# A change to a kernel

A Trainium2 kernel in raw Bass for eight cores. Each change is traced through the code before it is run; then its result is given, and at the end why.

## The inputs

The reference program's inputs, by name, type and shape, before any split over the cores:

~~~text
L0_attn_x: float32 [4, 2048, 2048]
L0_attn_Wkv_d: float32 [512, 2048]
L0_attn_bkv_d: float32 [512]
L0_attn_Wq_d: float32 [512, 2048]
L0_attn_bq_d: float32 [512]
L0_attn_Wk_u: float32 [1024, 512]
L0_attn_bk_u: float32 [1024]
L0_attn_Wq_u: float32 [1024, 512]
L0_attn_bq_u: float32 [1024]
L0_attn_Wv_u: float32 [2048, 512]
L0_attn_bv_u: float32 [2048]
L0_attn_Wrk: float32 [1024, 2048]
L0_attn_brk: float32 [1024]
L0_attn_Wrq: float32 [1024, 512]
L0_attn_brq: float32 [1024]
L0_attn_Wo: float32 [2048, 2048]
L0_attn_bo: float32 [2048]
L0_ffn_norm_w: float32 [2048]
L0_ffn_gate_w: float32 [16, 2048]
L0_ffn_gate_b: float32 [16]
L0_ffn_w1: float32 [16, 4096, 2048]
L0_ffn_b1: float32 [16, 4096]
L0_ffn_w2: float32 [16, 2048, 2048]
L0_ffn_b2: float32 [16, 2048]
~~~

## The kernel

This version passes the check below. Parts that the changes do not touch are left out, as marked.

~~~python
import contextlib
import math
import numpy as np
import concourse.bass as bass
import concourse.mybir as mybir
from concourse.bass_utils import run_bass_kernel_spmd
F32 = mybir.dt.float32
BF16 = mybir.dt.bfloat16
I32 = mybir.dt.int32
U32 = mybir.dt.uint32
AF = mybir.ActivationFunctionType
ALU = mybir.AluOpType
AX = mybir.AxisListType
B, S, E = 4, 2048, 2048
H, LAT, D, R = 16, 512, 128, 64
NEXP, II = 16, 2048
TOK = 1024
# ... lines 18 to 22 left out
CAP = TOK
NROW = NEXP * CAP
SKIP = 131072.0
NTILE = 32 + NEXP - 1
# ... lines 27 to 41 left out
KB = 1024
SEG_A = SBUF_BASE
SEG_B1 = SEG_A + 4 * KB
SEG_B2 = SEG_B1 + 64 * KB
SEG_C = SEG_B2 + 64 * KB
SEG_D = SEG_C + 16 * KB
SEG_E = SEG_D + 32 * KB
# ... lines 49 to 53 left out
def host_prep(inp):
    f32 = np.float32
    T = lambda a: np.ascontiguousarray(np.asarray(a, dtype=f32).T)
# ... lines 57 to 59 left out
    out["wku"] = _slab_pack(T(inp["L0_attn_Wk_u"]), 16, 64)
    out["wqu"] = _slab_pack(T(inp["L0_attn_Wq_u"]), 16, 64)
    out["wrk"] = _slab_pack(T(inp["L0_attn_Wrk"]), 16, 64)
# ... lines 63 to 69 stand in the diff
    out["bku"] = np.ascontiguousarray(np.tile(A("L0_attn_bk_u").reshape(16, 64).T, (2, 1)))
    out["bqu"] = np.ascontiguousarray(A("L0_attn_bq_u").reshape(16, 64).T)
    out["brk"] = np.ascontiguousarray(np.tile(A("L0_attn_brk").reshape(16, 64).T, (2, 1)))
    brq = np.zeros((128, 16), f32)
    brq[64:] = A("L0_attn_brq").reshape(16, 64).T
    out["brq"] = brq
    out["bvu"] = A("L0_attn_bv_u").reshape(1, 2048)
    out["bo"] = A("L0_attn_bo").reshape(1, 2048)
    out["normw"] = A("L0_ffn_norm_w").reshape(1, 2048)
    out["gateb"] = A("L0_ffn_gate_b").reshape(1, 16)
    out["gatew"] = _slab_pack(T(inp["L0_ffn_gate_w"]), 1, 16)
# ... lines 81 to 87 stand in the diff
        w1s[e] = w1p[e].T.reshape(16, 128, 2, 8, 256).transpose(3, 1, 0, 2, 4)
    out["w1s"] = w1s.reshape(16 * 8 * 128, 8192)
    out["b1r"] = np.ascontiguousarray(
        np.asarray(inp["L0_ffn_b1"], dtype=f32)[:, perm].reshape(16, 2, 8, 256).transpose(0, 2, 1, 3)
        .reshape(16, 4096))
# ... lines 93 to 102 left out
    rc = np.concatenate([NROW - CAP * np.arange(16), np.arange(16), tile, tile // 2, tile % 2,
                         128 * np.arange(8)]).astype(f32)
    p = np.arange(128)
    out["rc"] = np.concatenate([np.tile(rc, (128, 1)), p[:, None],
# ... lines 107 to 134 left out
    def up(self):
        self.n += 1
        return self.n
SEM_NAMES = (
# ... lines 139 to 141 left out
    "wh_ld0", "wh_ld1", "p3_ps", "p3_ev", "rp_ps", "rp_done", "qst1", "qst2",
    "wvu_ld", "bvu_ld", "qt_ld0", "qt_ld1", "v_ps", "v_ev", "sc_ps", "nms_rdy", "dd_rdy", "c1_rdy", "ex_rdy",
    "dg_rdy", "tr_ps", "tr_evd", "tr_eva", "pv_ps", "pv_ev", "at_st0", "at_st1",
    "wo_ld0", "wo_ld1", "wo_ld2", "wo_ld3", "bo_ld", "nw_ld", "attw_ld", "x1_ld0", "x1_ld1",
# ... lines 146 to 152 stand in the diff
    "y_ev", "ys_st0", "ys_st1", "ys_st2", "ys_st3", "ys_st4", "ys_st5", "ys_st6", "ys_st7",
    "yk_ld0", "yk_ld1", "acc_ld0", "acc_ld1", "x1r_ld0", "x1r_ld1", "cb_done",
# ... lines 155 to 157 left out
def build_program():
    nc = bass.Bass("TRN2", target_bir_lowering=False)
    gi = lambda name, shape: nc.dram_tensor(name, list(shape), F32, kind="ExternalInput").ap()
    d = {}
    d["xk"] = gi("xk", (SF, E))
    d["cosk"] = nc.dram_tensor("cosk", [128, SF], BF16, kind="ExternalInput").ap()
    d["sink"] = nc.dram_tensor("sink", [128, SF], BF16, kind="ExternalInput").ap()
    for n, shp in [
# ... lines 166 to 172 stand in the diff
                   ("gateb", (1, 16)), ("gatew", (1, 128, 16, 16)),
                   ("b1r", (16, 4096)), ("b2", (16, 2048)),
# ... lines 175 to 180 stand in the diff
    x1D = nc.dram_tensor("x1_scr", [TOK, E], F32, kind="Internal").ap()
    accD = nc.dram_tensor("acc_scr", [TOK, E], F32, kind="Internal").ap()
    tokD = nc.dram_tensor("tok_scr", [NROW + 128, E], BF16, kind="Internal").ap()
    yD = nc.dram_tensor("y_scr", [NTILE * 128, E], F32, kind="Internal").ap()
    attnD = nc.dram_tensor("attn_scr", [2, 128, 16, 512], BF16, kind="Internal").ap()
    qTD = nc.dram_tensor("qt_scr", [16, 128, TOK], BF16, kind="Internal").ap()
    qTDs = nc.dram_tensor("qts_scr", [16, 128, TOK], BF16, kind="Internal").ap()
    psum = nc.alloc_psum_tensor([128, 4096], F32)
    bank = lambda i: psum[:, i * 512:(i + 1) * 512]
    bank_bf = lambda i: psum[:, i * 512:(i + 1) * 512].bitcast(BF16)
    def sb(name, shape, dtype, offset):
        nbytes = int(np.prod(shape[1:])) * mybir.dt.size(dtype)
        assert SBUF_BASE <= offset and offset + nbytes <= SBUF_TOP, (name, offset, nbytes)
        return nc.alloc_sbuf_tensor_at(name, shape=shape, dtype=dtype, offset=offset)
    ident = sb("identb", [128, 128], BF16, SEG_A)
    ident32 = sb("ident32", [128, 128], F32, SEG_A + 256)
    gatew_sb = sb("gatew", [128, 16 * 16], F32, SEG_A + 1280)
    gateb_b = sb("gatebb", [128, 16], F32, SEG_A + 2304)
    stat = sb("stat", [128, 384], F32, SEG_A + 2432)
# ... lines 200 to 229 left out
    qThs = [sb(f"qThs{i}", [128, TOK], BF16, SEG_B1 + 4 * KB + i * 2 * KB) for i in range(2)]
    wvu_sb = sb("wvu", [128, 4 * 2048], BF16, SEG_B1 + 32 * KB)
    v4 = sb("v4", [128, 16 * 512], BF16, SEG_B1 + 48 * KB)
    probsT = [sb("probsT0", [128, 16 * 512], BF16, SEG_D),
              sb("probsT1", [128, 16 * 512], BF16, SEG_B1 + 8 * KB)]
    probs = [sb(f"probs{i}", [128, SF], BF16, SEG_D + 16 * KB + i * 4 * KB) for i in range(2)]
    bvu_b = sb("bvub", [128, 2048], F32, SEG_D + 24 * KB)
# ... lines 237 to 253 stand in the diff
    Mb = sb("Mb", [128, 128], BF16, SEG_R + 512)
    sidx = sb("sidx", [128, 32], I32, SEG_R + 768)
    gk = sb("gk", [128, 32], F32, SEG_R + 896)
    GT32 = stat[0:16, 256:384]
    lowb = sb("lowb", [128, 256], BF16, SEG_E + 26 * KB)
    cmpb = sb("cmpb", [128, 256], BF16, SEG_E + 26 * KB + 512)
    eqb = sb("eqb", [128, 256], BF16, SEG_E + 27 * KB)
    cnt = sb("cnt", [128, 16], F32, SEG_R + 1024)
# ... lines 262 to 283 stand in the diff
    actT = sb("actT", [128, MT * 2048], BF16, SEG_D)
    xr = [sb(f"xr{i}", [128, E], BF16, (SEG_E if i < 2 else SEG_D + 8 * KB) + i * 4 * KB) for i in range(4)]
    afs = [sb(f"afs{i}", [128, 256], F32, SEG_D + 24 * KB + i * KB) for i in range(2)]
    ufs = [sb(f"ufs{i}", [128, 256], F32, SEG_D + 26 * KB + i * KB) for i in range(2)]
    actb = [sb(f"actb{i}", [128, 256], BF16, SEG_D + 28 * KB + i * 512) for i in range(3)]
    yb_at = ([SEG_E + (18 + 2 * i) * KB for i in range(4)] +
             [SEG_C + 12 * KB, SEG_C + 14 * KB, SEG_D + 12 * KB, SEG_D + 14 * KB])
# ... lines 291 to 302 left out
    N_P3 = 96
    N_QT = 128
    def pe_program(e, sm):
# ... lines 306 to 343 left out
        def swapped(g):
            ro = 0 if g % 6 in (1, 3) else 64
            e.wait_ge(sm["p3_ev"], g + 1)
            if g >= 2:
                e.wait_ge(sm["rp_done"], g - 1)
# ... lines 349 to 353 left out
        for h in range(16):
            sl = h % 2
            e.wait_ge(sm[f"wh_ld{sl}"], 64 * (h // 2 + 1))
            for pair in range(2):
# ... lines 358 to 360 left out
                if g >= 3:
                    e.wait_ge(sm["p3_ev"], g - 2)
# ... lines 363 to 385 left out
            for tc in range(2):
                g = 6 * h + 4 + tc
                e.wait_ge(sm["p3_ev"], g - 3)
# ... lines 389 to 427 left out
        def weighted_values(k):
# ... lines 429 to 437 left out
            mm.then_inc(sm["pv_ps"], 1)
        e.wait_ge(sm["p3_ev"], N_P3)
        e.wait_ge(sm["rp_done"], N_P3)
# ... lines 441 to 460 left out
        def p5_rest(i):
            e.wait_ge(sm["t_rdy"], i + 1)
            if i > 0:
                e.wait_ge(sm["acc_rdy"], 4 * i)
            for g in range(4):
                tb = 4 + g % 2
                if g >= 2:
# ... lines 468 to 474 stand in the diff
                mm = e.matmul(bank(6)[:, 0:16], t32T[:, kc * 128:(kc + 1) * 128],
                              gatew_sb[:, kc * 16:(kc + 1) * 16], start=(kc == 0), stop=(kc == 15))
# ... lines 477 to 484 left out
            e.transpose(bank(4)[0:16, 0:128], gates[:, 16 * i:16 * i + 16], ident32[:, :]).then_inc(sm["gt_ps"], 1)
            e.wait_ge(sm["gt_ev"], i + 1)
            e.wait_ge(sm["sidx_rdy"], i + 1)
            for eo in range(4):
                e.matmul(bank(4 + eo), GT32, b2sb[0:16, eo * 512:(eo + 1) * 512],
                         start=True, stop=True).then_inc(sm["b2_ps"], 1)
        e.wait_ge(sm["pv_ev"], 32)
        e.wait_ge(sm["c_sp"], CSP_ALL)
        e.wait_ge(sm["c_pool"], 32)
# ... lines 494 to 507 stand in the diff
                p5_rest(i - 1)
        p5_rest(7)
        e.wait_ge(sm["acc_rdy"], 32)
# ... lines 511 to 513 left out
        mm.then_inc(sm["cnt_ps"], 1)
# ... lines 515 to 542 left out
        e.wait_ge(sm["b1_rdy"], 4)
# ... lines 544 to 588 left out
    def dve_program(e, sm):
        dv, seq = sm["dv"], Count()
        def stats(src):
            for bc in range(4):
                ins = e.bn_stats(out=stat[:, 2 + 6 * bc:8 + 6 * bc], in_=src[:, bc * 512:(bc + 1) * 512])
            ins.then_inc(dv, 1)
            e.wait_ge(dv, seq.up())
            return e.bn_aggr(out=stat[:, 0:2], in_=stat[:, 2:26])
        e.memset(epsb[:, :], EPS).then_inc(sm["c_eps"], 1)
        for kt in range(16):
            p = kt % 2
            e.wait_ge(sm[f"x_ld{p}"], 16 * (kt // 2 + 1))
            stats(xw[p]).then_inc(sm["bn_rdy"], 1)
# ... lines 602 to 604 left out
            e.tensor_scalar(out=xnb[p][:, :], in0=xw[p][:, :], scalar1=stat[:, 0:1],
                            scalar2=stat[:, 27 + 2 * p:28 + 2 * p],
                            op0=ALU.subtract, op1=ALU.mult).then_inc(sm["xn_rdy"], 1)
# ... lines 608 to 619 left out
        def rope_a(g):
# ... lines 621 to 624 left out
            if g >= 2:
                e.wait_ge(sm["rp_done"], g - 1)
            e.wait_ge(sm["p3_ev"], g + 1)
# ... lines 628 to 632 left out
        def rope_b(g, mul_done):
# ... lines 634 to 637 left out
            dst = (krs[g % 3][64:128, :] if r >= 4 else
                   kT[half, h * SF + r * 512: h * SF + (r + 1) * 512])
            e.tensor_add(dst, cosb[g % 2][half, :], rotb[g % 2][half, :]).then_inc(sm["rp_done"], 1)
# ... lines 641 to 676 left out
        def evacuate(n):
            k = n // 4
            if n % 4 == 0 and k >= 2:
                e.wait_ge(sm["pv_ps"], k - 1)
# ... lines 681 to 684 left out
        for hg in range(4):
            if hg > 0:
                e.wait_ge(sm["pv_ps"], 8 * hg)
            for kt in range(16):
                e.wait_ge(sm["v_ps"], hg * 16 + kt + 1)
                e.scalar_tensor_tensor(out=v4[:, kt * 512:(kt + 1) * 512], in0=bank(7), scalar=1.0,
                                       in1=bvu_b[:, hg * 512:(hg + 1) * 512],
                                       op0=ALU.mult, op1=ALU.add).then_inc(sm["v_ev"], 1)
            for j in range(32):
# ... lines 694 to 697 left out
                half_max(n, 1)
                if j > 0:
# ... lines 700 to 744 stand in the diff
            other = lg.unsqueeze(1).to_broadcast([128, 16, 16])
            own = lg.unsqueeze(2).to_broadcast([128, 16, 16])
# ... lines 747 to 750 left out
            e.tensor_mul(eqb[:, :], eqb[:, :], lowb[:, :]).then_inc(dv, 1)
            e.wait_ge(dv, seq.up())
            e.tensor_add(cmpb[:, :], cmpb[:, :], eqb[:, :]).then_inc(dv, 1)
# ... lines 754 to 764 stand in the diff
            e.reduce_sum(out=stat[:, 160:161], in_=eg, axis=AX.X).then_inc(dv, 1)
            e.wait_ge(dv, seq.up())
# ... lines 767 to 772 stand in the diff
            e.tensor_tensor(out=w, in0=rc[:, 0:16], in1=posw[:, 16 * i:16 * i + 16],
                            op=ALU.subtract).then_inc(dv, 1)
            e.wait_ge(dv, seq.up())
            e.tensor_mul(w, w, M).then_inc(dv, 1)
            e.wait_ge(dv, seq.up())
            v8 = stat[:, 32:40]
            e.max(out=v8, in_=w).then_inc(dv, 1)
# ... lines 780 to 804 stand in the diff
        b3 = lambda ap, n_, w_: ap.unsqueeze(1).to_broadcast([128, n_, w_])
        b2 = lambda ap, n_, w_: ap.unsqueeze(2).to_broadcast([128, n_, w_])
        as3 = lambda t, w_: t.rearrange("p (a b) -> p a b", b=w_)
        r_e, r_s, r_half, r_par, r_i = (rc[:, 16:32], rc[:, 32:80], rc[:, 80:128], rc[:, 128:176],
                                        rc[:, 176:184])
        pcol, kmod = rc[:, 184:185], rc[:, 185:186]
# ... lines 811 to 828 left out
        for dst, src in ((ps, pe), (ss, se)):
            e.tensor_mul(as3(sq1[:, 0:256], 16), as3(lowb[:, :], 16), b3(src, 16, 16)).then_inc(dv, 1)
            e.wait_ge(dv, seq.up())
            e.reduce_sum(out=dst, in_=as3(sq1[:, 0:256], 16), axis=AX.X).then_inc(dv, 1)
# ... lines 833 to 844 left out
        e.tensor_tensor(out=both(off)[1], in0=pe, in1=both(lo)[1], op=ALU.subtract).then_inc(dv, 1)
        e.wait_ge(dv, seq.up())
        e.tensor_scalar(out=both(off)[1], in0=both(off)[1], scalar1=2.0, scalar2=None, op0=ALU.mult)
        e.tensor_scalar(out=unit, in0=r_s, scalar1=pairs, scalar2=None, op0=ALU.subtract).then_inc(dv, 1)
# ... lines 849 to 858 left out
        e.tensor_mul(oh[:, :], sq1[:, :], sq2[:, :]).then_inc(dv, 1)
        e.wait_ge(dv, seq.up())
        for dst, src in ((es, re), (ns, rn), (offs, off)):
            e.tensor_mul(as3(sq1[:, :], 32), as3(oh[:, :], 32), b3(src, 48, 32)).then_inc(dv, 1)
            e.wait_ge(dv, seq.up())
            e.reduce_sum(out=dst, in_=as3(sq1[:, :], 32), axis=AX.X).then_inc(dv, 1)
# ... lines 865 to 878 left out
        e.scalar_tensor_tensor(out=xif, in0=row, scalar=-float(NROW), in1=ok, op0=ALU.add,
                               op1=ALU.mult).then_inc(dv, 1)
# ... lines 881 to 890 left out
        for r_, tab, n_ in ((r1, idx1, 8), (r2, idx2, 4)):
            e.scalar_tensor_tensor(out=r_, in0=r_, scalar=-SKIP, in1=val, op0=ALU.add,
                                   op1=ALU.mult).then_inc(dv, 1)
# ... lines 894 to 897 left out
        ins.then_inc(sm["tab_rdy"], 1)
        e.wait_ge(sm["tab_rdy"], 1)
        def result_rows():
# ... lines 901 to 903 left out
            e.tensor_scalar(out=first, in0=ps, scalar1=256.0, scalar2=None, op0=ALU.mult).then_inc(dv, 1)
# ... lines 905 to 907 left out
            e.scalar_tensor_tensor(out=yd, in0=ya, scalar=128.0, in1=in_pairs, op0=ALU.mult,
                                   op1=ALU.subtract).then_inc(dv, 1)
# ... lines 910 to 924 left out
            e.tensor_mul(posw[:, :], posw[:, :], Mb[:, :]).then_inc(dv, 1)
# ... lines 926 to 933 left out
            for k in range(4):
# ... lines 935 to 937 left out
                e.tensor_mul(hit, hit, as3(gates[:, :], 16)).then_inc(dv, 1)
# ... lines 939 to 943 left out
            ins.then_inc(sm["yk_rdy"], 1)
            e.wait_ge(sm["yk_rdy"], 1)
# ... lines 946 to 955 left out
        def product(a):
# ... lines 957 to 960 left out
            e.scalar_tensor_tensor(out=actb[a % 3][:, :], in0=ufs[a % 2][:, :], scalar=1.0,
                                   in1=afs[a % 2][:, :], op0=ALU.add,
                                   op1=ALU.mult).then_inc(sm["act_rdy"], 1)
        e.wait_ge(sm["acc_st"], 128)
# ... lines 965 to 987 left out
        for i in range(8):
            ip = i % 2
            e.wait_ge(sm[f"acc_ld{ip}"], 16 * (i // 2 + 1))
            e.wait_ge(sm[f"yk_ld{ip}"], 64 * (i // 2 + 1))
            for k in range(4):
                e.scalar_tensor_tensor(out=accr[ip][:, :], in0=yk[ip][k][:, :],
                                       scalar=gk[:, 4 * i + k:4 * i + k + 1], in1=accr[ip][:, :],
                                       op0=ALU.mult, op1=ALU.add).then_inc(sm["cb_done"], 1)
                e.wait_ge(sm["cb_done"], 4 * i + k + 1)
            stats(accr[ip]).then_inc(sm["st7_rdy"], 1)
            e.wait_ge(sm["rs7_rdy"], i + 1)
            e.tensor_scalar(out=accr[ip][:, :], in0=accr[ip][:, :], scalar1=stat[:, 0:1],
                            scalar2=stat[:, 27:28], op0=ALU.subtract, op1=ALU.mult).then_inc(dv, 1)
            e.wait_ge(dv, seq.up())
            e.wait_ge(sm[f"x1r_ld{ip}"], 16 * (i // 2 + 1))
            e.tensor_add(x1r[ip][:, :], x1r[ip][:, :], accr[ip][:, :]).then_inc(sm["o_rdy"], 1)
    def act_program(e, sm):
        ac, seq = sm["ac"], Count()
        def rsqrt(dst, src):
            e.activation(out=dst, in_=src, func=AF.Ln, bias=epsb[:, 0:1]).then_inc(ac, 1)
            e.wait_ge(ac, seq.up())
            return e.activation(out=dst, in_=dst, func=AF.Exp, scale=-0.5)
# ... lines 1010 to 1016 left out
        for kt in range(16):
            p = kt % 2
            e.wait_ge(sm["bn_rdy"], kt + 1)
            rsqrt(stat[:, 27 + 2 * p:28 + 2 * p], stat[:, 1:2]).then_inc(sm["rs_rdy"], 1)
# ... lines 1021 to 1024 left out
        for g in range(N_P3):
# ... lines 1026 to 1028 left out
            if g >= 3:
                e.wait_ge(sm["rp_done"], g - 2)
# ... lines 1031 to 1033 left out
            dst, bias = ((krs[g % 3][0:64, :], bqu_sb[0:64, h:h + 1]) if r >= 4 else
# ... lines 1035 to 1038 left out
            e.activation(out=krs[g % 3][ro:ro + 64, :], in_=bank(g % 4)[ro:ro + 64, :], func=AF.Identity,
                         bias=rope_bias[ro:ro + 64, h:h + 1]).then_inc(sm["p3_ev"], 1)
        def evacuate(n):
            k = n // 4
            if n % 4 == 0 and k >= 2:
                e.wait_ge(sm["pv_ps"], k - 1)
# ... lines 1045 to 1049 left out
        def values_out(k):
            e.wait_ge(sm["pv_ps"], k + 1)
            if k >= 2:
                e.wait_ge(sm[f"at_st{k % 2}"], 16 * (k // 2))
            e.copy(out=strip[k % 2][:, :], in_=bank(6)).then_inc(sm["pv_ev"], 1)
        def exponentials(n, half):
# ... lines 1056 to 1059 left out
            e.activation(out=probs[par][:, half * 1024:half * 1024 + 1024],
                         in_=psum[:, half * 1024:half * 1024 + 1024], func=AF.Exp,
                         bias=stat[:, sc + 2 + half:sc + 3 + half], scale=SCALE,
                         accum_out=stat[:, sc + 6 + half:sc + 7 + half]).then_inc(sm["ex_rdy"], 1)
        for n in range(N_QT):
# ... lines 1065 to 1071 left out
                evacuate(n - 1)
            if j % 4 == 1 and j > 1:
                values_out(n // 4 - 1)
# ... lines 1075 to 1095 stand in the diff
            e.copy(out=xT3[:, t * 16:t * 16 + 8, :],
                   in_=bank_bf(6)[:, 0:1024]).then_inc(sm["xt_evA"], 1)
        def act_tile(a, t, q):
            e.wait_ge(sm["at_ps"], a + 1)
            e.copy(out=actT[:, t * 2048 + q * 256: t * 2048 + q * 256 + 256],
                   in_=bank_bf(4 + a % 2)[:, 0:256]).then_inc(sm["at_ev"], 1)
        e.wait_ge(sm["acc_st"], 128)
# ... lines 1103 to 1130 left out
        for i in range(8):
            e.wait_ge(sm["st7_rdy"], i + 1)
            rsqrt(stat[:, 27:28], stat[:, 1:2]).then_inc(sm["rs7_rdy"], 1)
    def pool_program(e, sm):
# ... lines 1135 to 1154 left out
        for h in range(16):
# ... lines 1156 to 1159 left out
            for tc in range(2):
                g = 6 * h + 4 + tc
                rp = g % 3
                cols = slice(tc * 512, (tc + 1) * 512)
                st = sm[f"qst{rp}"]
                e.wait_ge(sm["rp_done"], g + 1)
                e.dma_start(out=qTD[h, :, cols], in_=krs[rp][:, :]).then_inc(st, 16)
                e.dma_start(out=qTDs[h, 0:64, cols], in_=krs[rp][64:128, :]).then_inc(st, 16)
# ... lines 1168 to 1173 stand in the diff
        for r in range(32):
# ... lines 1175 to 1196 stand in the diff
            for part in range(3):
                e.tensor_copy(out=b1h[:, :], in_=b1f[:, :]).then_inc(pl, 1)
                e.wait_ge(pl, pseq.up())
                e.tensor_scalar(out=b1g[:, :], in0=b1h[:, :], scalar1=third[0:48, part:part + 1],
                                scalar2=None, op0=ALU.mult).then_inc(pl, 1)
                e.wait_ge(pl, pseq.up())
                e.tensor_add(b1s[0:48, cols], b1s[0:48, cols], b1g[:, :]).then_inc(pl, 1)
                if part < 2:
                    e.tensor_sub(b1f[:, :], b1f[:, :], b1h[:, :]).then_inc(pl, 1)
# ... lines 1206 to 1211 stand in the diff
        e.reg_mov(last2, 16 * 4 * 128 - 1)
        row_of = lambda tab, c: bass.IndirectOffsetOnAxis(ap=tab[:, c:c + 1].bitcast(U32), axis=0)
        def weight_loads(rnd):
            k, q = ROUNDS[rnd]
            for i, c in enumerate(LEADS[k]):
# ... lines 1217 to 1225 left out
        def gather_tokens(z):
            c = SEQ[z][2]
            if z >= 4:
                e.wait_ge(sm["xt_psA"], z - 3)
                e.wait_ge(sm["xt_psD"], z - 3)
# ... lines 1231 to 1236 stand in the diff
            for k in range(4):
                e.indirect_dma_start(out=tokD[:, :], out_offset=bass.IndirectOffsetOnAxis(
                                         ap=sidx[:, 4 * i + k:4 * i + k + 1].bitcast(U32), axis=0),
                                     in_=trow[i % 2][:, :], in_offset=None,
                                     bounds_check=last_row, oob_is_err=False).then_inc(sm[f"sc_st{i % 2}"], 16)
        e.wait_ge(sm["b2_ps"], 32)
        e.wait_ge(sm["sc_st0"], 256)
        e.wait_ge(sm["sc_st1"], 256)
# ... lines 1245 to 1254 stand in the diff
        for rnd, (k, q) in enumerate(ROUNDS):
            last = ITEM_NO[k, q, len(TILES[k]) - 1]
# ... lines 1257 to 1264 left out
        for i in range(8):
            ip = i % 2
            if i >= 2:
                e.wait_ge(sm["cb_done"], 4 * (i - 1))
            for k in range(4):
                e.indirect_dma_start(out=yk[ip][k][:, :], out_offset=None, in_=yD[:, :],
                                     in_offset=row_of(yrow, 4 * i + k), bounds_check=last_y,
                                     oob_is_err=False).then_inc(sm[f"yk_ld{ip}"], 16)
    def sp_program(e, sm):
        csp = sm["c_sp"]
        e.dma_start(out=ident32[:, :], in_=d["ident"][:, :]).then_inc(csp, 16)
        e.dma_start(out=gatew_sb[:, :], in_=d["gatew"][0].rearrange("p a b -> p (a b)")).then_inc(csp, 16)
        e.dma_start(out=gateb_b[:, :], in_=d["gateb"][0:1, :].to_broadcast([128, 16])).then_inc(csp, 16)
        e.dma_start(out=cosk[:, :], in_=d["cosk"][:, :]).then_inc(csp, 16)
        e.dma_start(out=sink[:, :], in_=d["sink"][:, :]).then_inc(csp, 16)
        for nm, dst in (("bkv", bkv_sb), ("bqd", bqd_sb), ("bku", bku_sb),
                        ("bqu", bqu_sb), ("brk", brk_sb), ("brq", brq_sb)):
            e.dma_start(out=dst[:, :], in_=d[nm][:, :]).then_inc(csp, 16)
# ... lines 1283 to 1291 left out
        e.wait_ge(sm["p3_ps"], N_P3)
        e.wait_ge(sm["rp_done"], N_P3)
        e.wait_ge(sm["qst1"], 48 * 16)
        e.wait_ge(sm["qst2"], 48 * 16)
# ... lines 1296 to 1343 stand in the diff
            if i >= 2:
                e.wait_ge(sm[f"out_st{ip}"], 16 * (i // 2))
            e.dma_start(out=accr[ip][:, :], in_=accD[rows, :]).then_inc(sm[f"acc_ld{ip}"], 16)
            e.dma_start(out=x1r[ip][:, :], in_=x1D[rows, :]).then_inc(sm[f"x1r_ld{ip}"], 16)
# ... lines 1348 to 1352 left out
        e.wait_ge(sm["x1_st0"], 64)
        e.wait_ge(sm["x1_st1"], 64)
        e.wait_ge(sm["acc_st"], 128)
# ... lines 1356 to 1367 left out
        sm = {n: stack.enter_context(nc.semaphore(n)) for n in SEM_NAMES}
# ... lines 1369 to 1384 left out
~~~

## The check

Each version is built for the chip and then run in the instruction-level simulator with its race detector on. The run must end, and the outputs must be finite and agree with the reference within bounds. A version can fail by a data race, a semaphore race, a deadlock, NaN or inf, wrong values, a read of memory that it has not written, or a refusal by the build. The simulator fills memory that was never written with NaN and refuses most reads of bytes that still belong to an earlier tile.

## Change 1, to the kernel above

~~~diff
--- before.py
+++ after.py
@@ -63,7 +63,8 @@
     out["wrq"] = _slab_pack(T(inp["L0_attn_Wrq"]), 16, 64)
     out["wvu"] = _slab_pack(T(inp["L0_attn_Wv_u"]), 1, 2048)
     wo = T(inp["L0_attn_Wo"])
-    out["wo"] = np.ascontiguousarray(wo.reshape(16, 128, 4, 512).transpose(1, 0, 2, 3))
+    import ml_dtypes as _mld
+    out["wo"] = np.ascontiguousarray(wo.reshape(16, 128, 4, 512).transpose(2, 1, 0, 3)).astype(_mld.bfloat16)
     A = lambda k: np.asarray(inp[k], dtype=f32)
     out["bkv"] = np.ascontiguousarray(A("L0_attn_bkv_d").reshape(4, 128).T)
     out["bqd"] = np.ascontiguousarray(A("L0_attn_bq_d").reshape(4, 128).T)
@@ -81,7 +82,6 @@
     w1 = np.asarray(inp["L0_ffn_w1"], dtype=f32)
     perm = np.concatenate([np.arange(0, 2 * II, 2), np.arange(1, 2 * II, 2)])
     w1p = w1[:, perm, :]
-    import ml_dtypes as _mld
     bf16 = _mld.bfloat16
     w1s = np.empty((16, 8, 128, 16, 2, 256), bf16)
     for e in range(16):
@@ -146,7 +146,7 @@
     "wo_ps", "wo_ev", "st5_rdy", "rs5_rdy", "x1_rdy", "t_rdy", "tt_ps", "tt_ev",
     "tr_rdy", "lg_ps", "lg_ev", "ng_rdy", "eg_rdy", "M_rdy", "G_rdy", "pos_ps", "sidx_rdy",
     "gt_ps", "gt_ev", "b2_ld", "b2_ps", "acc_rdy", "x1_st0", "x1_st1", "acc_st",
-    "sc_st0", "sc_st1", "cnt_ps", "tab_rdy", "c_pool", "rt_ld", "tok_z", "yk_rdy",
+    "sc_st0", "sc_st1", "cnt_ps", "tab_rdy", "c_pool", "rt_ld", "th_ld", "tok_z", "yk_rdy",
     "xr_ld0", "xr_ld1", "xr_ld2", "xr_ld3", "xt_psA", "xt_psD", "xt_evA", "xt_evD",
     "w_ld0", "w_ld1", "w_ld2", "w_ld3", "w_ld4", "w_ld5", "w_ld6", "w_ld7",
     "b1_ld", "b1_rdy", "pl", "sel_rdy", "it_ps", "af_rdy", "h_ev", "sf_rdy", "act_rdy", "at_ps", "at_ev",
@@ -166,7 +166,7 @@
                    ("wkv", (1, 128, 16, 512)), ("wqd", (1, 128, 16, 512)),
                    ("wku", (16, 128, 4, 64)), ("wqu", (16, 128, 4, 64)),
                    ("wrk", (16, 128, 16, 64)), ("wrq", (16, 128, 4, 64)),
-                   ("wvu", (1, 128, 4, 2048)), ("wo", (128, 16, 4, 512)),
+                   ("wvu", (1, 128, 4, 2048)),
                    ("bkv", (128, 4)), ("bqd", (128, 4)), ("bku", (128, 16)),
                    ("bqu", (64, 16)), ("brk", (128, 16)), ("brq", (128, 16)),
                    ("bvu", (1, 2048)), ("bo", (1, 2048)), ("normw", (1, 2048)),
@@ -175,6 +175,7 @@
                    ("ident", (128, 128)), ("tri", (128, 128)), ("lower", (1, 256)),
                    ("rc", (128, 186)), ("third", (128, 3)), ("swap", (128, 64))]:
         d[n] = gi(n, shp)
+    d["wo"] = nc.dram_tensor("wo", [4, 128, 16, 512], BF16, kind="ExternalInput").ap()
     for n, rows in (("w1s", 16 * 8 * 128), ("w2s", 16 * 4 * 128)):
         d[n] = nc.dram_tensor(n, [rows, 8192], BF16, kind="ExternalInput").ap()
     out = nc.dram_tensor("out", [TOK, E], F32, kind="ExternalOutput").ap()
@@ -237,17 +238,18 @@
     strip = [sb(f"strip{i}", [128, 512], BF16, SEG_E + 16 * KB + i * KB) for i in range(2)]
     diag = [[sb(f"diag{i}{h}", [128, 128], BF16, SEG_E + 18 * KB + (2 * i + h) * 256) for h in range(2)]
             for i in range(2)]
-    wo_sb = sb("wo", [128, 16 * 4 * 512], BF16, SEG_B1)
+    wo_sb = [sb(f"wo{i}", [128, 16 * 512], BF16, at) for i, at in enumerate(
+        [SEG_B1 + 32 * KB, SEG_B2, SEG_B2 + 16 * KB, SEG_B2 + 32 * KB])]
     bo_b = sb("bob", [128, 2048], F32, SEG_D)
     normw_b = sb("normwb", [128, 2048], F32, SEG_D + 16 * KB)
-    x1b = [sb(f"x1b{i}", [128, E], F32, SEG_B2 + 32 * KB + i * 8 * KB) for i in range(2)]
-    af32 = [sb(f"af32{i}", [128, E], F32, SEG_B2 + 48 * KB + i * 8 * KB) for i in range(2)]
-    xn1b = sb("xn1b", [128, E], F32, SEG_D + 8 * KB)
-    tw = sb("tw", [128, E], F32, SEG_D + 24 * KB)
+    x1b = [sb(f"x1b{i}", [128, E], F32, SEG_B1 + i * 8 * KB) for i in range(2)]
+    af32 = sb("af32", [128, E], F32, SEG_B1 + 48 * KB)
+    xn1b = [sb("xn1b0", [128, E], F32, SEG_D + 8 * KB), sb("xn1b1", [128, E], F32, SEG_B1 + 24 * KB)]
+    tw = [sb("tw0", [128, E], F32, SEG_D + 24 * KB), sb("tw1", [128, E], F32, SEG_B1 + 16 * KB)]
     attw = sb("attw", [128, 16 * 512], BF16, SEG_C)
     trow = [sb(f"trow{i}", [128, E], BF16, SEG_E + i * 4 * KB) for i in range(2)]
-    b2sb = sb("b2sb", [16, 2048], F32, SEG_B2)
-    t32T = sb("t32T", [128, 16 * 128], F32, SEG_E + 18 * KB)
+    b2sb = sb("b2sb", [16, 2048], F32, SEG_B1 + 56 * KB)
+    t32T = sb("t32T", [128, 16 * 128], F32, SEG_B2 + 48 * KB)
     SEG_R = SEG_E + 16 * KB
     trib = sb("trib", [128, 128], BF16, SEG_R)
     onesb = sb("onesb", [128, 128], BF16, SEG_R + 256)
@@ -262,22 +264,22 @@
     xidx = sb("xidx", [128, 48], I32, SEG_R + 1088)
     eqsel = sb("eqsel", [128, 48], F32, SEG_R + 1280)
     idx1 = sb("idx1", [128, 384], I32, SEG_D + 24 * KB + 5632)
-    zero = sb("zero", [128, E], BF16, SEG_E + 8 * KB)
+    zero = sb("zero", [128, E], BF16, SEG_E + 19 * KB)
     yrow = sb("yrow", [128, 32], I32, SEG_D + 24 * KB + 7168)
     ymax = sb("ymax", [128, 64], F32, SEG_D + 24 * KB + 7168 + 128)
     idx2 = sb("idx2", [128, 192], I32, SEG_E + 27 * KB)
     b1s = sb("b1s", [128, 4096], BF16, SEG_E + 8 * KB)
-    rc = sb("rc", [128, 186], F32, SEG_B2 + 8 * KB)
-    third = sb("third", [128, 3], F32, SEG_B2 + 8 * KB + 768)
-    sq1 = sb("sq1", [128, 1536], F32, SEG_B2 + 9 * KB)
-    sq2 = sb("sq2", [128, 1536], F32, SEG_B2 + 48 * KB)
-    oh = sb("oh", [128, 1536], F32, SEG_B2 + 56 * KB)
-    rt = sb("rt", [128, 928], F32, SEG_B2 + 15 * KB)
-    posw = sb("posw", [128, 128], F32, SEG_B2 + 19 * KB)
-    gates = sb("gates", [128, 128], F32, SEG_B2 + 19 * KB + 512)
-    b1f = sb("b1f", [48, 1024], F32, SEG_B2 + 21 * KB)
-    b1g = sb("b1g", [48, 1024], F32, SEG_B2 + 25 * KB)
-    b1h = sb("b1h", [48, 1024], BF16, SEG_B2 + 29 * KB)
+    rc = sb("rc", [128, 186], F32, SEG_B2 + 56 * KB)
+    sq1 = sb("sq1", [128, 1536], F32, SEG_B2)
+    sq2 = sb("sq2", [128, 1536], F32, SEG_B2 + 6 * KB)
+    oh = sb("oh", [128, 1536], F32, SEG_B2 + 12 * KB)
+    rt = sb("rt", [128, 928], F32, SEG_B2 + 57 * KB)
+    posw = sb("posw", [128, 128], F32, SEG_B2 + 61 * KB)
+    gates = sb("gates", [128, 128], F32, SEG_B2 + 61 * KB + 512)
+    b1f = sb("b1f", [48, 1024], F32, SEG_E)
+    b1g = sb("b1g", [48, 1024], F32, SEG_E + 4 * KB)
+    b1h = sb("b1h", [48, 1024], BF16, SEG_E + 23 * KB)
+    third = sb("third", [128, 3], F32, SEG_E + 25 * KB)
     ring = sb("ring", [128, 8 * 8192], BF16, SEG_B1)
     slot_ap = lambda i: ring[:, i * 8192:(i + 1) * 8192]
     xT = sb("xT", [128, MT * 2048], BF16, SEG_C)
@@ -468,7 +470,7 @@
                     e.wait_ge(sm["tt_ev"], 4 * i + g - 1)
                 for j in range(4):
                     mm = e.transpose(bank(tb)[:, j * 128:(j + 1) * 128],
-                                     tw[:, (g * 4 + j) * 128:(g * 4 + j + 1) * 128], ident32[:, :])
+                                     tw[i % 2][:, (g * 4 + j) * 128:(g * 4 + j + 1) * 128], ident32[:, :])
                 mm.then_inc(sm["tt_ps"], 1)
             e.wait_ge(sm["tt_ev"], 4 * i + 4)
             for kc in range(16):
@@ -494,14 +496,14 @@
         e.wait_ge(sm["c_ones"], 1)
         e.wait_ge(sm["b2_ld"], 16)
         for i in range(8):
-            e.wait_ge(sm["attw_ld"], 16 * (i // 4 + 1))
+            e.wait_ge(sm["attw_ld"], 16 * (i // 4 + 2))
             if i > 0:
                 e.wait_ge(sm["wo_ev"], 4 * i)
             for eo in range(4):
                 e.wait_ge(sm[f"wo_ld{eo}"], 16)
                 for h in range(16):
                     mm = e.matmul(bank(eo), attw[:, h * 512 + (i % 4) * 128: h * 512 + (i % 4) * 128 + 128],
-                                  wo_sb[:, (h * 4 + eo) * 512:(h * 4 + eo + 1) * 512],
+                                  wo_sb[eo][:, h * 512:(h + 1) * 512],
                                   start=(h == 0), stop=(h == 15))
                 mm.then_inc(sm["wo_ps"], 1)
             if i > 0:
@@ -700,45 +702,16 @@
                     evacuate(n - 1)
             scales(32 * hg + 31)
             evacuate(32 * hg + 31)
-        def norm(src, dst, k, sig):
-            stats(src).then_inc(sm["st5_rdy"], 1)
-            e.wait_ge(sm["rs5_rdy"], k)
-            return e.tensor_scalar(out=dst[:, :], in0=src[:, :], scalar1=stat[:, 0:1],
-                                   scalar2=stat[:, 27:28], op0=ALU.subtract,
-                                   op1=ALU.mult).then_inc(sig, 1)
-        def p5_chain(i):
-            ip = i % 2
-            if i > 0:
-                e.wait_ge(sm["tt_ps"], 4 * i)
-                e.wait_ge(sm["tr_rdy"], i)
-            norm(af32[ip], tw, 3 * i + 1, dv)
-            e.wait_ge(dv, seq.up())
-            e.wait_ge(sm[f"x1_ld{ip}"], 16 * (i // 2 + 1))
-            e.tensor_add(x1b[ip][:, :], x1b[ip][:, :], tw[:, :]).then_inc(sm["x1_rdy"], 1)
-            e.wait_ge(sm["x1_rdy"], i + 1)
-            if i > 0:
-                e.wait_ge(sm["acc_st"], 16 * i)
-            norm(x1b[ip], xn1b, 3 * i + 2, dv)
-            e.wait_ge(dv, seq.up())
-            stats(xn1b).then_inc(dv, 1)
-            e.wait_ge(dv, seq.up())
-            e.tensor_mul(stat[:, 30:31], stat[:, 0:1], stat[:, 0:1]).then_inc(dv, 1)
-            e.wait_ge(dv, seq.up())
-            e.tensor_add(stat[:, 30:31], stat[:, 30:31], stat[:, 1:2]).then_inc(sm["st5_rdy"], 1)
-            e.wait_ge(sm["rs5_rdy"], 3 * i + 3)
-            e.tensor_scalar_mul(tw[:, :], xn1b[:, :], stat[:, 31:32]).then_inc(dv, 1)
-            e.wait_ge(dv, seq.up())
-            if i == 0:
-                e.wait_ge(sm["nw_ld"], 16)
-            e.tensor_mul(tw[:, :], tw[:, :], normw_b[:, :]).then_inc(sm["t_rdy"], 1)
+        def gate_inputs(i):
             if i > 0:
                 e.wait_ge(sm["lg_ps"], i)
             for g in range(4):
                 e.wait_ge(sm["tt_ps"], 4 * i + g + 1)
                 e.tensor_copy(out=t32T3[:, g * 4:g * 4 + 4, 0:128],
                               in_=bank(4 + g % 2)).then_inc(sm["tt_ev"], 1)
+        def ranks(i):
             e.wait_ge(sm["lg_ps"], i + 1)
-            lg, eg, w = stat[:, 64:80], stat[:, 112:128], stat[:, 40:56]
+            lg, M = stat[:, 64:80], stat[:, 96:112]
             e.tensor_add(lg, bank(6)[:, 0:16], gateb_b[:, :]).then_inc(sm["lg_ev"], 1)
             e.wait_ge(sm["lg_ev"], i + 1)
             e.reduce_max(out=stat[:, 88:89], in_=lg, axis=AX.X, negate=True).then_inc(sm["ng_rdy"], 1)
@@ -754,11 +727,12 @@
             e.wait_ge(dv, seq.up())
             e.reduce_sum(out=stat[:, 144:160], in_=sq(cmpb), axis=AX.X).then_inc(dv, 1)
             e.wait_ge(dv, seq.up())
-            M = stat[:, 96:112]
             e.tensor_scalar(out=M, in0=stat[:, 144:160], scalar1=3.5, scalar2=None,
                             op0=ALU.is_lt).then_inc(dv, 1)
             e.wait_ge(dv, seq.up())
             e.tensor_copy(out=Mb[:, i * 16:i * 16 + 16], in_=M).then_inc(sm["M_rdy"], 1)
+        def gate_weights(i):
+            M, eg = stat[:, 96:112], stat[:, 112:128]
             e.wait_ge(sm["eg_rdy"], i + 1)
             e.tensor_mul(eg, eg, M).then_inc(dv, 1)
             e.wait_ge(dv, seq.up())
@@ -767,6 +741,8 @@
             e.reciprocal(out=stat[:, 161:162], in_=stat[:, 160:161]).then_inc(dv, 1)
             e.wait_ge(dv, seq.up())
             e.tensor_scalar_mul(gates[:, 16 * i:16 * i + 16], eg, stat[:, 161:162]).then_inc(sm["G_rdy"], 1)
+        def rows_of(i):
+            M, w = stat[:, 96:112], stat[:, 40:56]
             e.wait_ge(sm["pos_ps"], i + 1)
             e.tensor_copy(out=posw[:, 16 * i:16 * i + 16], in_=bank(7)[:, 0:16]).then_inc(dv, 1)
             e.wait_ge(dv, seq.up())
@@ -780,25 +756,60 @@
             e.wait_ge(dv, seq.up())
             e.tensor_scalar(out=sidx[:, 4 * i:4 * i + 4], in0=v8[:, 0:4], scalar1=-1.0,
                             scalar2=float(NROW), op0=ALU.mult, op1=ALU.add).then_inc(sm["sidx_rdy"], 1)
+        def add_b2(i):
+            xn = xn1b[i % 2]
             for eo in range(4):
                 e.wait_ge(sm["b2_ps"], 4 * i + eo + 1)
-                e.tensor_add(xn1b[:, eo * 512:(eo + 1) * 512], bank(4 + eo),
-                             xn1b[:, eo * 512:(eo + 1) * 512]).then_inc(sm["acc_rdy"], 1)
+                e.tensor_add(xn[:, eo * 512:(eo + 1) * 512], bank(4 + eo),
+                             xn[:, eo * 512:(eo + 1) * 512]).then_inc(sm["acc_rdy"], 1)
+        def normed(i, k):
+            e.wait_ge(sm["rs5_rdy"], 3 * i + k)
+            return dict(scalar1=stat[:, 0:1], scalar2=stat[:, 27:28], op0=ALU.subtract, op1=ALU.mult)
         e.wait_ge(sm["bo_ld"], 16)
         e.wait_ge(sm["c_pool"], 32)
-        e.wait_ge(sm["rt_ld"], 32)
+        e.wait_ge(sm["rt_ld"], 16)
         e.wait_ge(sm["pv_ps"], 32)
         e.memset(onesb[:, :], 1.0).then_inc(sm["c_ones"], 1)
         for i in range(8):
-            if i > 0:
-                p5_chain(i - 1)
+            ip = i % 2
             for eo in range(4):
                 e.wait_ge(sm["wo_ps"], 4 * i + eo + 1)
-                e.scalar_tensor_tensor(out=af32[i % 2][:, eo * 512:(eo + 1) * 512], in0=bank(eo),
+                e.scalar_tensor_tensor(out=af32[:, eo * 512:(eo + 1) * 512], in0=bank(eo),
                                        scalar=1.0, in1=bo_b[:, eo * 512:(eo + 1) * 512],
                                        op0=ALU.mult, op1=ALU.add).then_inc(sm["wo_ev"], 1)
             e.wait_ge(sm["wo_ev"], 4 * i + 4)
-        p5_chain(7)
+            stats(af32).then_inc(sm["st5_rdy"], 1)
+            if i > 0:
+                gate_inputs(i - 1)
+            if i >= 2:
+                e.wait_ge(sm["tt_ps"], 4 * (i - 1))
+                e.wait_ge(sm["tr_rdy"], i - 1)
+            e.tensor_scalar(out=tw[ip][:, :], in0=af32[:, :], **normed(i, 1)).then_inc(dv, 1)
+            e.wait_ge(dv, seq.up())
+            e.wait_ge(sm[f"x1_ld{ip}"], 16 * (i // 2 + 1))
+            e.tensor_add(x1b[ip][:, :], x1b[ip][:, :], tw[ip][:, :]).then_inc(sm["x1_rdy"], 1)
+            e.wait_ge(sm["x1_rdy"], i + 1)
+            stats(x1b[ip]).then_inc(sm["st5_rdy"], 1)
+            if i > 0:
+                ranks(i - 1)
+            if i >= 2:
+                e.wait_ge(sm["acc_st"], 16 * (i - 1))
+            e.tensor_scalar(out=xn1b[ip][:, :], in0=x1b[ip][:, :], **normed(i, 2)).then_inc(dv, 1)
+            e.scalar_tensor_tensor(out=stat[:, 30:31], in0=stat[:, 1:2], scalar=stat[:, 27:28],
+                                   in1=stat[:, 27:28], op0=ALU.mult, op1=ALU.mult).then_inc(sm["st5_rdy"], 1)
+            e.wait_ge(dv, seq.up())
+            if i > 0:
+                gate_weights(i - 1)
+            if i == 0:
+                e.wait_ge(sm["nw_ld"], 16)
+            e.wait_ge(sm["rs5_rdy"], 3 * i + 3)
+            e.scalar_tensor_tensor(out=tw[ip][:, :], in0=xn1b[ip][:, :], scalar=stat[:, 31:32],
+                                   in1=normw_b[:, :], op0=ALU.mult, op1=ALU.mult).then_inc(sm["t_rdy"], 1)
+            if i > 0:
+                rows_of(i - 1)
+                add_b2(i - 1)
+        for step in (gate_inputs, ranks, gate_weights, rows_of, add_b2):
+            step(7)
         e.wait_ge(sm["cnt_ps"], 1)
         e.tensor_copy(out=cnt[:, :], in_=bank(7)[:, 0:16]).then_inc(dv, 1)
         e.wait_ge(dv, seq.up())
@@ -1075,21 +1086,32 @@
             if j == 31:
                 evacuate(n)
                 values_out(n // 4)
-        for i in range(8):
-            for k, (dst, src) in enumerate(((27, 1), (27, 1), (31, 30))):
-                e.wait_ge(sm["st5_rdy"], 3 * i + k + 1)
-                rsqrt(stat[:, dst:dst + 1], stat[:, src:src + 1]).then_inc(sm["rs5_rdy"], 1)
-            e.wait_ge(sm["t_rdy"], i + 1)
-            if i >= 2:
-                e.wait_ge(sm[f"sc_st{i % 2}"], 64 * (i // 2))
-            e.copy(out=trow[i % 2][:, :], in_=tw[:, :]).then_inc(sm["tr_rdy"], 1)
+        def scale_of(i, k, dst, src):
+            e.wait_ge(sm["st5_rdy"], 3 * i + k)
+            rsqrt(stat[:, dst:dst + 1], stat[:, src:src + 1]).then_inc(sm["rs5_rdy"], 1)
+        def gate_exp(i):
             e.wait_ge(sm["ng_rdy"], i + 1)
             e.activation(out=stat[:, 112:128], in_=stat[:, 64:80], func=AF.Exp,
                          bias=stat[:, 88:89]).then_inc(sm["eg_rdy"], 1)
+        def gates_out(i):
             e.wait_ge(sm["gt_ps"], i + 1)
             if i > 0:
                 e.wait_ge(sm["b2_ps"], 4 * i)
             e.copy(out=GT32, in_=bank(4)[0:16, 0:128]).then_inc(sm["gt_ev"], 1)
+        for i in range(8):
+            scale_of(i, 1, 27, 1)
+            scale_of(i, 2, 27, 1)
+            if i > 0:
+                gate_exp(i - 1)
+            scale_of(i, 3, 31, 30)
+            if i > 0:
+                gates_out(i - 1)
+            e.wait_ge(sm["t_rdy"], i + 1)
+            if i >= 2:
+                e.wait_ge(sm[f"sc_st{i % 2}"], 64 * (i // 2))
+            e.copy(out=trow[i % 2][:, :], in_=tw[i % 2][:, :]).then_inc(sm["tr_rdy"], 1)
+        gate_exp(7)
+        gates_out(7)
         def token_tile(z):
             t = SEQ[z][1]
             e.wait_ge(sm["xt_psA"], z + 1)
@@ -1168,6 +1190,8 @@
                 e.dma_start(out=qTDs[h, 64:128, cols], in_=krs[rp][0:64, :]).then_inc(st, 16)
         e.wait_ge(sm["p3_ps"], N_P3)
         e.dma_start(out=wvu_sb[:, :], in_=flat(d["wvu"][0])).then_inc(sm["wvu_ld"], 16)
+        e.wait_ge(sm["p3_ev"], N_P3)
+        e.wait_ge(sm["rp_done"], N_P3)
         pl, pseq = sm["pl"], Count()
         e.memset(zero[:, :], 0.0).then_inc(pl, 1)
         e.wait_ge(pl, pseq.up())
@@ -1175,22 +1199,9 @@
             e.dma_start(out=tokD[r * 512:(r + 1) * 512, :].rearrange("(p a) c -> p a c", a=4),
                         in_=zero[:, :].unsqueeze(1).to_broadcast([128, 4, E])).then_inc(sm["tok_z"], 16)
         e.dma_start(out=tokD[NROW:NROW + 128, :], in_=zero[:, :]).then_inc(sm["tok_z"], 16)
-        last_row = e.alloc_register("last_row")
-        last_y = e.alloc_register("last_y")
-        e.reg_mov(last_row, NROW)
-        e.reg_mov(last_y, NTILE * 128 - 1)
-        e.wait_ge(sm["pv_ps"], 32)
-        for eo in range(4):
-            e.dma_start(out=wo_sb[:, :].rearrange("p (h e n) -> p h e n", h=16, e=4)[:, :, eo, :],
-                        in_=d["wo"][:, :, eo, :]).then_inc(sm[f"wo_ld{eo}"], 16)
-        e.wait_ge(sm["at_st0"], 256)
-        e.wait_ge(sm["at_st1"], 256)
-        e.dma_start(out=trib[:, :], in_=d["tri"][:, :]).then_inc(sm["c_pool"], 16)
-        e.dma_start(out=lowb[:, :], in_=d["lower"][0:1, :].to_broadcast([128, 256])).then_inc(sm["c_pool"], 16)
-        e.wait_ge(sm["tok_z"], 528)
         e.memset(b1s[:, :], 0.0).then_inc(pl, 1)
         e.wait_ge(pl, pseq.up())
-        e.wait_ge(sm["rt_ld"], 32)
+        e.wait_ge(sm["th_ld"], 16)
         for c in range(4):
             cols = slice(c * 1024, (c + 1) * 1024)
             e.wait_ge(sm["b1_ld"], 48 * (c + 1))
@@ -1206,6 +1217,15 @@
                     pseq.up()
                 e.wait_ge(pl, pseq.up())
             e.nop().then_inc(sm["b1_rdy"], 1)
+        last_row = e.alloc_register("last_row")
+        last_y = e.alloc_register("last_y")
+        e.reg_mov(last_row, NROW)
+        e.reg_mov(last_y, NTILE * 128 - 1)
+        e.wait_ge(sm["pv_ps"], 32)
+        e.wait_ge(sm["at_st0"], 256)
+        e.wait_ge(sm["at_st1"], 256)
+        e.dma_start(out=trib[:, :], in_=d["tri"][:, :]).then_inc(sm["c_pool"], 16)
+        e.dma_start(out=lowb[:, :], in_=d["lower"][0:1, :].to_broadcast([128, 256])).then_inc(sm["c_pool"], 16)
         last1 = e.alloc_register("last1")
         last2 = e.alloc_register("last2")
         e.reg_mov(last1, 16 * 8 * 128 - 1)
@@ -1231,6 +1251,7 @@
             e.indirect_dma_start(out=xr[z % 4][:, :], out_offset=None, in_=tokD[:, :],
                                  in_offset=row_of(xidx, c), bounds_check=last_row,
                                  oob_is_err=False).then_inc(sm[f"xr_ld{z % 4}"], 16)
+        e.wait_ge(sm["tok_z"], 528)
         for i in range(8):
             e.wait_ge(sm["tr_rdy"], i + 1)
             e.wait_ge(sm["sidx_rdy"], i + 1)
@@ -1245,10 +1266,11 @@
         e.wait_ge(sm["tab_rdy"], 1)
         for z in range(4):
             gather_tokens(z)
+        e.wait_ge(sm["x1_st0"], 64)
+        e.wait_ge(sm["x1_st1"], 64)
+        e.wait_ge(sm["acc_st"], 128)
         weight_loads(0)
         weight_loads(1)
-        e.wait_ge(sm["x1_st0"], 64)
-        e.wait_ge(sm["x1_st1"], 64)
         e.wait_ge(sm["yk_rdy"], 1)
         weight_loads(2)
         weight_loads(3)
@@ -1296,48 +1318,64 @@
         e.dma_start(out=bvu_b[:, :], in_=d["bvu"][0:1, :].to_broadcast([128, 2048])).then_inc(sm["bvu_ld"], 16)
         load_q(0)
         load_q(1)
+        e.dma_start(out=third[:, :], in_=d["third"][:, :]).then_inc(sm["th_ld"], 16)
         for k in range(32):
             h, qg = k // 2, k % 2
             if qg == 1 and h + 2 < 16:
                 e.wait_ge(sm["sc_ps"], 16 * h + 16)
                 load_q(h + 2)
             e.wait_ge(sm["pv_ev"], k + 1)
+            if k % 8 == 7 and k < 24:
+                eo = k // 8 + 1
+                e.dma_start(out=wo_sb[eo][:, :],
+                            in_=d["wo"][eo].rearrange("p h n -> p (h n)")).then_inc(sm[f"wo_ld{eo}"], 16)
+            if k == 24:
+                e.dma_start(out=wo_sb[0][:, :],
+                            in_=d["wo"][0].rearrange("p h n -> p (h n)")).then_inc(sm["wo_ld0"], 16)
+                e.wait_ge(sm["at_st0"], 16 * 12)
+                e.wait_ge(sm["at_st1"], 16 * 12)
+                e.dma_start(out=attw[:, 0:12 * 512].rearrange("p (h q) -> p h q", h=12),
+                            in_=attnD[0][:, 0:12, :]).then_inc(sm["attw_ld"], 16)
+            if k % 2 == 1 and k < 8:
+                i = k // 2
+                if i > 0:
+                    e.wait_ge(sm["b1_rdy"], i)
+                for part in range(3):
+                    e.dma_start(out=b1f[16 * part:16 * part + 16, :],
+                                in_=d["b1r"][:, i * 1024:(i + 1) * 1024]).then_inc(sm["b1_ld"], 16)
             e.dma_start(out=attnD[qg, :, h, :], in_=strip[k % 2][:, :]).then_inc(sm[f"at_st{k % 2}"], 16)
         def p5_load(i):
-            if i % 4 == 0:
-                if i > 0:
-                    e.wait_ge(sm["wo_ps"], 4 * i)
+            if i == 0:
+                e.dma_start(out=attw[:, 12 * 512:16 * 512].rearrange("p (h q) -> p h q", h=4),
+                            in_=attnD[0][:, 12:16, :]).then_inc(sm["attw_ld"], 16)
+            if i == 4:
+                e.wait_ge(sm["wo_ps"], 16)
                 e.dma_start(out=attw[:, :].rearrange("p (h q) -> p h q", h=16),
-                            in_=attnD[i // 4]).then_inc(sm["attw_ld"], 16)
+                            in_=attnD[1]).then_inc(sm["attw_ld"], 16)
             if i >= 2:
                 e.wait_ge(sm[f"x1_st{i % 2}"], 16 * (i // 2))
             e.dma_start(out=x1b[i % 2][:, :],
                         in_=d["xk"][i * 128:(i + 1) * 128, :]).then_inc(sm[f"x1_ld{i % 2}"], 16)
-        def p5_store(i):
-            rows = slice(i * 128, (i + 1) * 128)
+        def x1_store(i):
             e.wait_ge(sm["x1_rdy"], i + 1)
-            e.dma_start(out=x1D[rows, :], in_=x1b[i % 2][:, :]).then_inc(sm[f"x1_st{i % 2}"], 16)
+            e.dma_start(out=x1D[i * 128:(i + 1) * 128, :], in_=x1b[i % 2][:, :]).then_inc(sm[f"x1_st{i % 2}"], 16)
+        def acc_store(i):
             e.wait_ge(sm["acc_rdy"], 4 * i + 4)
-            e.dma_start(out=accD[rows, :], in_=xn1b[:, :]).then_inc(sm["acc_st"], 16)
+            e.dma_start(out=accD[i * 128:(i + 1) * 128, :], in_=xn1b[i % 2][:, :]).then_inc(sm["acc_st"], 16)
         e.wait_ge(sm["pv_ps"], 32)
         e.dma_start(out=bo_b[:, :], in_=d["bo"][0:1, :].to_broadcast([128, 2048])).then_inc(sm["bo_ld"], 16)
         e.dma_start(out=normw_b[:, :], in_=d["normw"][0:1, :].to_broadcast([128, 2048])).then_inc(sm["nw_ld"], 16)
         e.dma_start(out=b2sb[:, :], in_=d["b2"][:, :]).then_inc(sm["b2_ld"], 16)
         e.dma_start(out=rc[:, :], in_=d["rc"][:, :]).then_inc(sm["rt_ld"], 16)
-        e.dma_start(out=third[:, :], in_=d["third"][:, :]).then_inc(sm["rt_ld"], 16)
         e.wait_ge(sm["at_st0"], 256)
         e.wait_ge(sm["at_st1"], 256)
-        for i in range(8):
-            p5_load(i)
-            if i < 4:
-                if i > 0:
-                    e.wait_ge(sm["b1_rdy"], i)
-                for part in range(3):
-                    e.dma_start(out=b1f[16 * part:16 * part + 16, :],
-                                in_=d["b1r"][:, i * 1024:(i + 1) * 1024]).then_inc(sm["b1_ld"], 16)
-            if i > 0:
-                p5_store(i - 1)
-        p5_store(7)
+        for i in range(10):
+            if i < 8:
+                p5_load(i)
+            if 1 <= i < 9:
+                x1_store(i - 1)
+            if i >= 2:
+                acc_store(i - 2)
         def p7_load(i):
             ip = i % 2
             rows = slice(i * 128, (i + 1) * 128)
~~~

### Trace

1. The hunks, in order.
- `host_prep`: `wo` becomes `[4,128,16,512]` bf16. The `_mld` import moves up.
- Semaphores: `th_ld` is new.
- DRAM: `d["wo"]` is declared BF16.
- SBUF: `wo_sb` becomes four 16 KiB tiles. `x1b`, `af32` (one copy), `xn1b` and `tw` (two each), `b2sb`, `t32T`, `zero`, `rc`, `third`, `sq1`, `sq2`, `oh`, `rt`, `posw`, `gates` and `b1f/g/h` move.
- PE: `tw[i % 2]`, the `attw_ld` threshold, and `wo_sb[eo]` indexing.
- DVE: `p5_chain` is split into steps, and tile i-1's gate work is interleaved with tile i.
- ACT: the matching split.
- Pool: b1 work moves before `pv_ps` 32, the `tok_z` and `x1_st` waits move, and an `acc_st` wait is new.
- SP: weights, attention and b1 loads move into the 32-trip loop. `p5_store` is split into `x1_store` and `acc_store`, run over ten trips.

2. Layout of `wo`. `reshape(16,128,4,512).transpose(2,1,0,3)` gives [eo, p, h, n]. `d["wo"][eo]` flattened as (h n) puts head h at `h*512`, which is what `wo_sb[eo][:, h * 512:(h + 1) * 512]` reads. The source and destination are both BF16, so no cast occurs in a DMA on SP, where the Trainium skill ties casts to the GpSimd queue. This agrees.

3. Do the moved tiles overlap each other during the phase?
- B1 in KiB: `x1b` 0–16, `tw1` 16–24, `xn1b1` 24–32, `wo0` 32–48, `af32` 48–56, `b2sb` 56–64.
- B2: `wo1`–`wo3` 0–48, `t32T` 48–56, `rc` 56 to about 56.73, `rt` 57–60.63, `posw` 61–61.5, `gates` 61.5–62.
- D: `bo` 0–8, `xn1b0` 8–16, `normw` 16–24, `tw0` 24–32.
- `sq1`, `sq2`, `oh` at B2 0–18 cover `wo1` and 2 KiB of `wo2`, but their printed uses follow `cnt_ps`, and DVE has consumed `wo_ps` 32 by then.

The phase layout is disjoint.

4. `attw_ld`. Increments come at k == 24 (16), `p5_load(0)` (32) and `p5_load(4)` (48). PE waits 32 for i = 0..3 and 48 for i = 4..7. The first two DMAs share the semaphore, but 32 is the full sum of both, and the third waits for `wo_ps` 16, which follows PE's wait for 32. At k = 24, twelve stores of each parity were issued, and `at_st0` and `at_st1` are awaited at 192; heads 0–11 are in DRAM. The earlier tenant of SEG_C is declared in left-out lines.

5. Early `wo` loads. `wo0` overlays `wvu`. `pv_ev` 25 follows the weighted values of k = 24, which use the last value group; PE is in order, so the `wvu` reads appear finished. `wo1`–`wo3` follow `pv_ev` 8, 16 and 24; the place of `kT` is left out.

6. b1 path on Pool. Does `trow` (SEG_E 0–8 KiB) collide with `b1f` and `b1g`? Pool waits on `pl` after each group, then issues the two `c_pool` DMAs; DVE waits `c_pool` 32 before the loop, and ACT writes `trow` only after `t_rdy`. That orders it. Could SP hang at k = 3 on `b1_rdy` 1? Pool needs `th_ld` 16 (issued before the loop) and `b1_ld` 48 (issued at k = 1), and waits `pv_ps` 32 only after all four pieces. No cycle there. `zero` at 19–23 KiB is clear of `b1s`, `b1h` and `third`, and `tok_z` 528 is now awaited before the scatters. Whether 19–23 KiB held `krs` is in left-out lines.

7. Phase order across PE, DVE and ACT, for i = 1. PE runs output tile 1 and then `p5_rest(0)`, needing `t_rdy` 1 from DVE trip 0. DVE takes `wo_ps` 5..8, posts `st5_rdy` 4, copies `tt_ps` 1..4, posts 5, runs `ranks(0)`, posts 6, then awaits `eg_rdy` 1. ACT does scales 4 and 5, `gate_exp(0)`, scale 6, `gates_out(0)`. Each wait is met by an earlier item of another list. The final trip's `step(7)` list mirrors the ACT tail. No deadlock appears.

8. Statistics columns. `stat[:, 30:31]` = var·rstd² replaces a second statistics pass over a zero-mean tile: mean square is var/(var+eps), equal up to rounding. ACT rewrites column 27 only after a later `st5_rdy`, behind DVE's reads. Columns 64–161 are separate from 0–31.

9. `tw` and `xn1b` reuse. For i = 2, `tw[0]` waits `tt_ps` 4 and `tr_rdy` 1, both of tile 0. `xn1b[0]` waits `acc_st` 16, tile 0's store, and no later acc store is in flight because it needs `acc_rdy` 8. Ordered.

10. `x1b` reuse. SP's order is now:
- trip 0: load 0;
- trip 1: load 1, `x1_store(0)` after `x1_rdy` 1;
- trip 2: load 2, `x1_store(1)`, `acc_store(0)`.

Load 2 rewrites `x1b[0]` after only `x1_st0` 16. That proves the store DMA has read the tile. Has DVE? In trip 0, `x1_rdy` 1 is posted by the add; afterwards DVE still runs `stats(x1b[ip])`, awaits `rs5_rdy` 2, and reads `in0=x1b[ip][:, :]` in the `normed(0, 2)` scaling. SP waits on nothing posted after those reads: `x1_store(0)` needs `x1_rdy` 1, and `acc_store(0)`, with `acc_rdy` 4, comes after load 2.

11. Is another edge present? The removed `p5_store(0)` waited `acc_rdy` 4 in trip 1, ahead of load 2; that wait covered the reads. The engines run independently and synchronise only through semaphores, as the Trainium skill says in its architecture overview, so a store that usually takes longer than DVE gives no order.

12. Later loads. Load 3 follows `acc_store(0)`, whose `acc_rdy` 4 is posted by `add_b2(0)` in DVE trip 1, after `normed(1, 2)` read `x1b[1]`. Load 5 follows `acc_store(2)`, hence DVE trip 3's reads; load 7 follows `acc_store(4)`, trip 5. Load 2 alone lacks such a predecessor.

13. Ring loads. Pool waits `tab_rdy`, `x1_st` and `acc_st` before `weight_loads(0)`, covering stores out of B1; `b2_ps` 32 covers `b2sb`. Slot choice lies in left-out lines.

14. The unordered pair is the SP load of tile 2 into `x1b[0]` against DVE's statistics and scaling reads of tile 0. It is present in the order of every run; wrong values would need the DMA actually to arrive first. A race detector is expected to report it before outputs are compared. The open places (old tenants of SEG_C and SEG_E) carry less weight. Forecast: a data race.

Verdict before the run: it fails with a data race (chance of passing: 10 in 100).

### Result

The version failed with a data race.

~~~text
RaceCondition: Single-core race (core 0)
WRITE(x1b0_110) without proper synchronization with prior op READ(x1b0_110) which is DVE instruction #2027, but this WRITE is only synchronized with DVE instructions through #2021. The current op is SDMA packets on HWDGE queue of SP (qSPDynamicHW) engines 0,1,2,3,4,5,6,7,8,9,10,11,12,13,14,15 (#118 on engine 0).
Prior Instruction I-25617 : DVE TensorScalarPtr out=[dt.float32@xn1b0_113_set:[[2048, 128], [1, 2048]]] in=[dt.float32@x1b0_110_set:[[2048, 128], [1, 2048]], dt.float32@stat_48_set:[[384, 128], [1, 1]], dt.float32@stat_48_set+27:[[384, 128], [1, 1]]] op0=AluOpType.subtract reverse0=False op1=AluOpType.mult reverse1=False apply_transpose=False is_tensor_scalar_addr=False is_scalar_tensor_tensor=False is_tensor_tensor_scan=False negate_second_output=False  update:S[dv]++1
Current Instruction I-35815 :  SP DMACopy out=[dt.float32@x1b0_110_set:[[2048, 128], [1, 2048]]] in=[dt.float32@xk_set+524288:[[2048, 128], [1, 2048]]] queue=qSPDynamicHW mode=Copy oob_is_err=True cce_op=AluOpType.bypass single_packet=False ant_dge_precooked=True  update:S[x1_ld0]+=16
~~~

## Trying a fix

Step 10 found it: xk_set+524288 is tile 2, whose load into `x1b0` is ordered through DVE #2021, the `x1_rdy` add. READ #2027 is `normed(0, 2)`. The load needs a later DVE count; `t_rdy` i - 1 serves all tiles directly and keeps both stores' places.

~~~diff
--- before.py
+++ after.py
@@ -1355,4 +1355,5 @@
             if i >= 2:
                 e.wait_ge(sm[f"x1_st{i % 2}"], 16 * (i // 2))
+                e.wait_ge(sm["t_rdy"], i - 1)
             e.dma_start(out=x1b[i % 2][:, :],
                         in_=d["xk"][i * 128:(i + 1) * 128, :]).then_inc(sm[f"x1_ld{i % 2}"], 16)
~~~

For load i, `t_rdy` i - 1 comes from DVE trip i - 2, after its `dv` wait on the scaling that reads `x1b`. That trip needs only loads up to i - 2 and acc stores up to i - 4, all issued by SP earlier, so no cycle appears. The new wait adds no count or space. The remaining risk is a second fault hidden behind this one, likely at left-out tenants of SEG_C or SEG_E. Chance of passing: 85 in 100.

The patched version passed the check.

The run confirms that `t_rdy` orders load 2 behind every DVE read of tile 0 in `x1b[0]`, and that it causes no deadlock; the patched version was not run on a chip. The patch cures the fault. It gives up overlap of load 2 with tile 0's last scaling; for loads 3 to 7 the `acc_store` waits already order more. "needs only loads" is too narrow: trip 0 also needs `nw_ld` 16, issued before the loop.

## Why change 1 failed

The rule, from the kernel's semaphores and the message: a DMA may rewrite a tile only behind signals that cover every earlier reader of the tile on other engines. Before the change, `acc_rdy` in the undivided `p5_store` gave that signal. By the Trainium skill's architecture overview, unsynced access is a real hazard, so a chip is exposed to tile 2's input replacing tile 0's sum. Whether the DMA wins there is not run.

The trace in hindsight. The forecast was right. Steps 10 and 11 decided it. Step 12's recount holds; loads 4 and 6, left unstated there, follow `acc_rdy` 8 and 16. Steps 4, 5, 6 and 13 left old tenants or slot choice to left-out lines. The patched version differs only by the `t_rdy` wait, so for this check those doubts are settled; on a chip they are not run. The trace named no second fault, and the run showed none.

To carry over. When a store routine is split and one of its waits moves behind the next load, list the readers which that wait covered for the rewritten buffer, and find for every reuse, the first included, signals that cover all of them.
